# A change to a kernel

A Trainium2 kernel in Tile. Each change is traced through the code before it is run; then its result is given, and at the end why.

## The inputs

From the reference program:

~~~python
kernel_name = 'mk_prb_d1_jaxref_r2_d10c29'
_drawn_inputs = setup_inputs
def setup_inputs(seed: int=0):
    np.random.seed(seed)
    _w = jnp.asarray
    def _L0_attn_setup():
        import jax, jax.numpy as jnp
        import numpy as np
        B, S, D, H = (4, 1024, 512, 16)
        HD = D // H
        key = jax.random.key(seed)
        ks = jax.random.split(key, 5)
        s = 1.0 / np.sqrt(D)
        return {'x': jax.random.normal(ks[0], (B, S, D), dtype=jnp.float32), 'W_attn': jax.random.normal(ks[1], (D, 3 * D), dtype=jnp.float32) * s, 'b_attn': jnp.zeros((3 * D,), dtype=jnp.float32), 'W_proj': jax.random.normal(ks[2], (D, D), dtype=jnp.float32) * s, 'b_proj': jnp.zeros((D,), dtype=jnp.float32)}
    _L0_attn_in = _L0_attn_setup()
    def _L0_ffn_setup():
        import jax, jax.numpy as jnp
        import numpy as np
        BLOCK = 16
        _GRID = jnp.array([0.0, 0.5, 1.0, 1.5, 2.0, 3.0, 4.0, 6.0], dtype=jnp.float32)
        _MID = jnp.array([0.25, 0.75, 1.25, 1.75, 2.5, 3.5, 5.0], dtype=jnp.float32)
        def fp4_quant_dequant(x):
            shape = x.shape
            xb = x.reshape(shape[:-1] + (shape[-1] // BLOCK, BLOCK))
            scale = jnp.max(jnp.abs(xb), axis=-1, keepdims=True) / 6.0
            scale = jnp.maximum(scale, jnp.float32(1e-12))
            xn = xb / scale
            idx = jnp.searchsorted(_MID, jnp.abs(xn))
            q = _GRID[idx] * jnp.sign(xn) * scale
            return q.reshape(shape)
        def fp4_linear(x, w):
            xq = fp4_quant_dequant(x)
            wq = fp4_quant_dequant(w)
            return jnp.einsum('bsk,nk->bsn', xq, wq)
        key = jax.random.key(seed)
        k1, k2, k3, k4 = jax.random.split(key, 4)
        H, I = (512, 1408)
        x = jax.random.normal(k1, (4, 2048, H), dtype=jnp.float32)
        w_gate = jax.random.normal(k2, (I, H), dtype=jnp.float32) * 0.02
        w_up = jax.random.normal(k3, (I, H), dtype=jnp.float32) * 0.02
        w_down = jax.random.normal(k4, (H, I), dtype=jnp.float32) * 0.02
        return {'x': x, 'w_gate': w_gate, 'w_up': w_up, 'w_down': w_down}
    _L0_ffn_in = _L0_ffn_setup()
    _d = {'L0_attn_x': _L0_attn_in['x'], 'L0_attn_W_attn': _L0_attn_in['W_attn'], 'L0_attn_b_attn': _L0_attn_in['b_attn'], 'L0_attn_W_proj': _L0_attn_in['W_proj'], 'L0_attn_b_proj': _L0_attn_in['b_proj'], 'L0_ffn_w_gate': _L0_ffn_in['w_gate'], 'L0_ffn_w_up': _L0_ffn_in['w_up'], 'L0_ffn_w_down': _L0_ffn_in['w_down']}
    _x0 = _d['L0_attn_x']
    _d['L0_attn_x'] = jax.random.normal(jax.random.fold_in(jax.random.key(seed), 1), (8, 1024, 512), dtype=_x0.dtype)
    del _x0
    return _d
def setup_inputs(seed=0):
    import zlib
    import numpy as np
    out = dict(_drawn_inputs(seed))
    spreads = {'L0_attn_b_attn': (0.0, 0.1), 'L0_attn_b_proj': (0.0, 0.1)}
    factors = {}
    for name, (base, spread) in spreads.items():
        noise = np.random.default_rng([zlib.crc32(name.encode()), seed]).standard_normal(out[name].shape)
        drawn = base * np.exp(spread * noise) if base else spread * noise
        out[name] = jnp.asarray(drawn.astype(out[name].dtype))
    for name, factor in factors.items():
        out[name] = (out[name] * factor).astype(out[name].dtype)
    return out
~~~

## The kernel

This version passes the check below.

~~~python
from contextlib import ExitStack
import concourse.bass as bass
import concourse.tile as tile
from concourse import mybir
from concourse.masks import make_causal_mask, make_identity
from concourse._compat import with_exitstack
F32 = mybir.dt.float32
F32R = mybir.dt.float32r
BF16 = mybir.dt.bfloat16
I32 = mybir.dt.int32
AF = mybir.ActivationFunctionType
ALU = mybir.AluOpType
AX = mybir.AxisListType
PSUM = bass.MemoryType.PSUM
DRAM = bass.MemoryType.DRAM
P = 128
HEADS = 16
BLOCK = 16
EPS = 1e-5
MASKED = -1e30
@with_exitstack
def kernel_body(
    ctx: ExitStack,
    tc: tile.TileContext,
    x: bass.AP,
    w_attn: bass.AP,
    b_attn: bass.AP,
    w_proj: bass.AP,
    b_proj: bass.AP,
    w_gate: bass.AP,
    w_up: bass.AP,
    w_down: bass.AP,
    out: bass.AP,
):
    nc = tc.nc
    B, S, D = x.shape
    I = w_gate.shape[0]
    HD = D // HEADS
    NC = D // P
    NI = I // P
    NT = S // P
    QT = 2
    QW = QT * P
    HPC = P // HD
    QG = 4
    W = QG * P
    SCALE = HD**-0.5
    CW = 4 * P
    chunks = [(c, min(CW, I - c)) for c in range(0, I, CW)]
    const = ctx.enter_context(tc.tile_pool(name="const", bufs=1))
    p1 = ctx.enter_context(tc.tile_pool(name="p1", bufs=1))
    p2 = ctx.enter_context(tc.tile_pool(name="p2", bufs=2))
    p3 = ctx.enter_context(tc.tile_pool(name="p3", bufs=3))
    p4 = ctx.enter_context(tc.tile_pool(name="p4", bufs=4))
    dram = ctx.enter_context(tc.tile_pool(name="dram", bufs=2, space=DRAM))
    ps_s = ctx.enter_context(tc.tile_pool(name="ps_s", bufs=2, space=PSUM))
    ps_w = ctx.enter_context(tc.tile_pool(name="ps_w", bufs=2, space=PSUM))
    ps_g = ctx.enter_context(tc.tile_pool(name="ps_g", bufs=2, space=PSUM))
    ps_a = ctx.enter_context(tc.tile_pool(name="ps_a", bufs=1, space=PSUM))
    ident = const.tile([P, P], F32, name="ident")
    make_identity(nc, ident)
    mask = const.tile([P, P], F32, name="mask")
    make_causal_mask(nc, mask, mask_val=MASKED)
    power = const.tile([P, 1], F32, name="power")
    nc.gpsimd.memset(power, -0.5)
    ones_f = const.tile([P, P], F32, name="ones_f")
    nc.gpsimd.memset(ones_f, 1.0)
    ones = const.tile([P, P], F32R, name="ones")
    nc.vector.tensor_copy(ones, ones_f)
    shifts = []
    for k in range(2):
        sh = const.tile([P, QG, P], F32, name=f"shift{k}")
        nc.gpsimd.memset(sh, 0.0)
        shifts.append(sh)
    wp = const.tile([P, NC, D], F32, name="wp")
    bqk = const.tile([P, 2, NC], F32, name="bqk")
    bv = const.tile([P, NC], F32, name="bv")
    bp = const.tile([P, D], F32, name="bp")
    wgT = const.tile([P, NC, I], F32, name="wgT")
    wuT = const.tile([P, NC, I], F32, name="wuT")
    wdT = const.tile([P, NI, D], F32, name="wdT")
    def load_attention_weights():
        nc.sync.dma_start(out=bqk, in_=b_attn[0 : 2 * D].rearrange("(s c p) -> p s c", p=P, c=NC))
        nc.vector.tensor_scalar_mul(bqk[:, 0, :], bqk[:, 0, :], SCALE)
        nc.sync.dma_start(out=bv, in_=b_attn[2 * D : 3 * D].rearrange("(c p) -> p c", p=P))
        nc.sync.dma_start(out=bp, in_=b_proj.partition_broadcast(P))
        nc.sync.dma_start(out=wp, in_=w_proj.rearrange("(c p) f -> p c f", p=P))
    def quantised(src, w):
        nb = w // BLOCK
        blocks = lambda a: a.rearrange("p (n e) -> p n e", e=BLOCK)
        spread = lambda a: a.unsqueeze(2).broadcast_to([P, nb, BLOCK])
        scale = p4.tile([P, CW // BLOCK], F32, name="scale")[:, :nb]
        inv = p4.tile([P, CW // BLOCK], F32, name="inv")[:, :nb]
        nc.vector.tensor_reduce(scale, blocks(src), AX.X, ALU.max, apply_absolute_value=True)
        nc.vector.tensor_scalar(scale, scale, 1.0 / 6.0, 1e-12, ALU.mult, ALU.max)
        nc.vector.reciprocal(inv, scale)
        nc.vector.tensor_scalar_mul(inv, inv, 1.0 - 2.0**-24)
        xs = p2.tile([P, CW], F32, name="xs")[:, :w]
        step = p2.tile([P, CW], F32, name="step")[:, :w]
        nc.vector.tensor_tensor(blocks(xs), blocks(src), spread(inv), ALU.mult)
        nc.vector.tensor_scalar(
            step.bitcast(I32), xs.bitcast(I32), 0x7F800000, None, ALU.bitwise_and
        )
        nc.vector.tensor_scalar(step, step, 1.0, 1.5 * 2.0**22, ALU.max, ALU.mult)
        nc.vector.tensor_tensor(xs, xs, step, ALU.add)
        nc.vector.tensor_tensor(xs, xs, step, ALU.subtract)
        nc.vector.tensor_tensor(blocks(xs), blocks(xs), spread(scale), ALU.mult)
        return xs
    def transposed(dst, src, n, engine):
        pt = ps_g.tile([P, 512], F32, name="g")
        for i in range(n):
            nc.tensor.transpose(pt[:, i * P : (i + 1) * P], src[:, i * P : (i + 1) * P], ident)
        engine(dst, pt[:, : n * P].rearrange("p (n e) -> p n e", e=P))
    def quantise_weight(src, dst):
        rows, cols = src.shape
        for r in range(rows // P):
            for c in range(0, cols, CW):
                w = min(CW, cols - c)
                raw = p2.tile([P, CW], F32, name="hid")[:, :w]
                nc.sync.dma_start(out=raw, in_=src[r * P : (r + 1) * P, c : c + w])
                wq = quantised(raw, w)
                transposed(
                    dst[:, c // P : (c + w) // P, r * P : (r + 1) * P], wq, w // P, nc.scalar.copy
                )
    def prepare(b, t, xnT):
        i = t % QT
        xt = p2.tile([P, D], F32, name="xt")
        nc.sync.dma_start(out=xt, in_=x[b, t * P : (t + 1) * P, :])
        stats = p4.tile([P, 6], F32, name="stats")
        mv = p4.tile([P, 2], F32, name="mv")
        rstd = p4.tile([P, 1], F32, name="rstd")
        nc.vector.bn_stats(stats, xt)
        nc.vector.bn_aggr(mv, stats)
        nc.vector.tensor_scalar_add(rstd, mv[:, 1:2], EPS)
        nc.gpsimd.tensor_tensor(rstd, rstd, power, ALU.pow)
        xn = xt
        nc.vector.tensor_scalar(xn, xt, mv[:, 0:1], rstd, ALU.subtract, ALU.mult)
        transposed(xnT[:, :, i * P : (i + 1) * P], xn, NC, nc.scalar.copy)
        xq = quantised(xn, D)
        xqT = p1.tile([P, NC, P], F32, name="xqT")
        transposed(xqT, xq, NC, nc.scalar.copy)
        kept = dram.tile([P, NC, P], F32, name="xq_kept", bufs=NT + 4)
        nc.sync.dma_start(out=kept, in_=xqT)
        return kept
    def project(g, xnT, qk_kept, v_kept):
        wa_in = w_attn.rearrange("(c p) f -> p c f", p=P)
        def weights(col):
            wa = p2.tile([P, NC, 2 * P], F32, name="wa")
            nc.sync.dma_start(out=wa, in_=wa_in[:, :, col : col + 2 * P])
            return wa
        for s in range(2):
            for f in range(0, NC, 2):
                wa = weights(s * D + f * P)
                pq = ps_g.tile([P, 2, QW], F32, name="g")
                for j in range(2):
                    for c in range(NC):
                        nc.tensor.matmul(
                            pq[:, j, :],
                            lhsT=wa[:, c, j * P : (j + 1) * P],
                            rhs=xnT[:, c, :],
                            start=(c == 0),
                            stop=(c == NC - 1),
                        )
                full = p1.tile([P, 2, QW], F32, name="full")
                for j in range(2):
                    nc.scalar.activation(
                        full[:, j, :],
                        pq[:, j, :],
                        AF.Identity,
                        bias=bqk[:, s, f + j : f + j + 1],
                        scale=SCALE if s == 0 else 1.0,
                    )
                high = p2.tile([P, 2, QW], F32R, name="high")
                low = p2.tile([P, 2, QW], F32R, name="low")
                nc.vector.tensor_copy(high, full)
                nc.vector.tensor_tensor(low, full, high.bitcast(F32), ALU.subtract)
                for piece, part in ((0, high), (1, low)):
                    nc.sync.dma_start(
                        out=qk_kept[s, piece, f : f + 2, :, g * QW : (g + 1) * QW].rearrange("f p t -> p f t"),
                        in_=part.bitcast(F32),
                    )
        for f in range(0, NC, 2):
            wa = weights(2 * D + f * P)
            pv = ps_g.tile([P, QT, 2 * P], F32, name="g")
            for i in range(QT):
                for c in range(NC):
                    nc.tensor.matmul(
                        pv[:, i, :],
                        lhsT=xnT[:, c, i * P : (i + 1) * P],
                        rhs=wa[:, c, :],
                        start=(c == 0),
                        stop=(c == NC - 1),
                    )
            v = p1.tile([P, QT, 2 * P], F32, name="v")
            nc.scalar.copy(v, pv)
            nc.sync.dma_start(
                out=v_kept[g * QT : (g + 1) * QT, :, f * P : (f + 2) * P].rearrange("t p c -> p t c"), in_=v
            )
    def stack(pool, name, kept, pieces, f, t0):
        tl = pool.tile([P, HPC, W], F32R, name=name)
        for g, piece in enumerate(pieces):
            nc.sync.dma_start(
                out=tl.bitcast(F32)[g * HD : (g + 1) * HD],
                in_=kept[piece, f, :, t0 : t0 + W].rearrange("(r d) t -> d r t", d=HD),
            )
        return tl
    def attend(f, Q, qk_kept, v_kept, y_kept, ks, vs, sh):
        t0 = Q * W
        if Q == 0:
            ks.clear(), vs.clear()
        qs = stack(p2, "qs", qk_kept[0], (0, 0, 1, 1), f, t0)
        ks.append(stack(p3, "ks", qk_kept[1], (0, 1, 0, 1), f, t0))
        v = p3.tile([P, QG, P], F32, name="vs")
        nc.sync.dma_start(
            out=v, in_=v_kept[Q * QG : (Q + 1) * QG, :, f * P : (f + 1) * P].rearrange("t p c -> p t c")
        )
        vs.append(v)
        NH = QG * HPC
        top = p2.tile([P, 2, NH], F32, name="top")
        total = p2.tile([P, 2, NH], F32, name="total")
        for i in range(QG):
            for r in range(HPC):
                k = i * HPC + r
                for h in range(Q + 1):
                    n = W if h < Q else (i + 1) * P
                    sc = ps_s.tile([P, W], F32, name="s")
                    nc.tensor.matmul(
                        sc[:, :n],
                        lhsT=qs[:, r, i * P : (i + 1) * P],
                        rhs=ks[h][:, r, :n],
                        start=True,
                        stop=True,
                    )
                    if h == Q:
                        nc.vector.tensor_tensor(sc[:, n - P : n], sc[:, n - P : n], mask, ALU.add)
                    nc.vector.tensor_reduce(top[:, h, k : k + 1], sc[:, :n], AX.X, ALU.max, negate=True)
                    junk = p1.tile([P, W], BF16, name="junk")
                    nc.scalar.activation(
                        junk[:, :n],
                        sc[:, :n],
                        AF.Exp,
                        bias=top[:, h, k : k + 1],
                        accum_out=total[:, h, k : k + 1],
                    )
        neg = p2.tile([P, NH], F32, name="neg")
        if Q == 0:
            sums, tops = total[:, 0, :], top[:, 0, :]
        else:
            tops = p2.tile([P, NH], F32, name="tops")
            nc.vector.tensor_tensor(tops, top[:, 0, :], top[:, 1, :], ALU.min)
            less = p2.tile([P, 2, NH], F32, name="less")
            for h in range(2):
                nc.vector.tensor_tensor(less[:, h, :], tops, top[:, h, :], ALU.subtract)
            nc.scalar.activation(less, less, AF.Exp)
            nc.vector.tensor_tensor(less, less, total, ALU.mult)
            sums = p2.tile([P, NH], F32, name="sums")
            nc.vector.tensor_tensor(sums, less[:, 0, :], less[:, 1, :], ALU.add)
        logs = p2.tile([P, NH], F32, name="logs")
        nc.scalar.activation(logs, sums, AF.Ln)
        nc.vector.tensor_tensor(neg, tops, logs, ALU.subtract)
        high = p2.tile([P, NH], F32R, name="neg_high")
        nc.vector.tensor_copy(high, neg)
        sh4 = sh.rearrange("p i (r e) -> p i r e", e=HD)
        as4 = lambda a: a.rearrange("p (i r) -> p i r", r=HPC)
        nc.vector.tensor_copy(sh4[:, :, :, 0], as4(high.bitcast(F32)))
        nc.vector.tensor_tensor(sh4[:, :, :, 1], as4(neg), as4(high.bitcast(F32)), ALU.subtract)
        pt = ps_g.tile([P, W], F32, name="g")
        for i in range(QG):
            nc.tensor.transpose(pt[:, i * P : (i + 1) * P], sh[:, i, :], ident)
        shT = p2.tile([P, W], F32R, name="shT")
        nc.scalar.copy(shT, pt)
        y = ps_a.tile([P, W], F32, name="y")
        last = (Q + 1) * QG - 1
        for r0 in range(0, HPC, 2):
            for j in range(last + 1):
                h, jj = j // QG, j % QG
                q0 = jj * P if h == Q else 0
                pair = []
                for r in (r0, r0 + 1):
                    w = ps_w.tile([P, W], F32, name="w")
                    nc.tensor.matmul(
                        w[:, q0:],
                        lhsT=ones[r * HD : (r + 1) * HD, :],
                        rhs=shT[r * HD : (r + 1) * HD, q0:],
                        start=True,
                        stop=False,
                    )
                    pair.append(w)
                weights = []
                for r, w in zip((r0, r0 + 1), pair):
                    nc.tensor.matmul(
                        w[:, q0:],
                        lhsT=ks[h][:, r, jj * P : (jj + 1) * P],
                        rhs=qs[:, r, q0:],
                        start=False,
                        stop=True,
                    )
                    pr = p4.tile([P, W], F32, name="pr")
                    nc.scalar.activation(pr[:, q0:], w[:, q0:], AF.Exp)
                    if h == Q:
                        nc.gpsimd.affine_select(
                            out=pr[:, q0 : q0 + P],
                            in_=pr[:, q0 : q0 + P],
                            compare_op=ALU.is_ge,
                            fill=0.0,
                            base=0,
                            pattern=[[1, P]],
                            channel_multiplier=-1,
                        )
                    weights.append(pr)
                for r, pr in zip((r0, r0 + 1), weights):
                    nc.tensor.matmul(
                        y[r * HD : (r + 1) * HD, q0:],
                        lhsT=vs[h][:, jj, r * HD : (r + 1) * HD],
                        rhs=pr[:, q0:],
                        start=(j == 0),
                        stop=(j == last),
                        skip_group_check=True,
                    )
        ys = p1.tile([P, W], F32, name="ys")
        nc.scalar.activation(ys, y, AF.Identity, bias=bv[:, f : f + 1])
        nc.sync.dma_start(out=y_kept[f, :, t0 : t0 + W], in_=ys)
    def feed_forward(b, t, xq_kept):
        xqT = p3.tile([P, NC, P], F32, name="back")
        nc.sync.dma_start(out=xqT, in_=xq_kept)
        xr = p3.tile([P, D], F32, name="res")
        nc.sync.dma_start(out=xr, in_=x[b, t * P : (t + 1) * P, :])
        nc.gpsimd.tensor_tensor(xr, xr, bp, ALU.add)
        acc = ps_a.tile([P, D], F32, name="acc")
        for i0, w in chunks:
            gu = []
            for wT in (wgT, wuT):
                pg = ps_g.tile([P, CW], F32, name="g")
                for c in range(NC):
                    nc.tensor.matmul(
                        pg[:, :w],
                        lhsT=xqT[:, c, :],
                        rhs=wT[:, c, i0 : i0 + w],
                        start=(c == 0),
                        stop=(c == NC - 1),
                    )
                gu.append(pg)
            hid = p2.tile([P, CW], F32, name="hid")[:, :w]
            nc.scalar.activation(hid, gu[0][:, :w], AF.Silu)
            nc.vector.tensor_tensor(hid, hid, gu[1][:, :w], ALU.mult)
            hq = quantised(hid, w)
            hqT = p2.tile([P, CW // P, P], F32, name="hqT")
            transposed(hqT[:, : w // P, :], hq, w // P, nc.scalar.copy)
            for j in range(w // P):
                i = i0 // P + j
                nc.tensor.matmul(
                    acc, lhsT=hqT[:, j, :], rhs=wdT[:, i, :], start=(i == 0), stop=(i == NI - 1)
                )
        nc.vector.tensor_tensor(xr, acc, xr, ALU.add)
        kept = dram.tile([P, D], F32, name="part_kept", bufs=NT + 4)
        nc.sync.dma_start(out=kept, in_=xr)
        return kept
    def finish(b, t, y_kept, part_kept):
        yT = p3.tile([P, NC, P], F32, name="back")
        nc.sync.dma_start(out=yT, in_=y_kept[:, :, t * P : (t + 1) * P].rearrange("f p t -> p f t"))
        part = p3.tile([P, D], F32, name="res")
        nc.sync.dma_start(out=part, in_=part_kept)
        po = ps_g.tile([P, D], F32, name="g")
        for c in range(NC):
            nc.tensor.matmul(po, lhsT=yT[:, c, :], rhs=wp[:, c, :], start=(c == 0), stop=(c == NC - 1))
        nc.vector.tensor_tensor(part, po, part, ALU.add)
        nc.sync.dma_start(out=out[b, t * P : (t + 1) * P, :], in_=part)
    def kept_of_batch():
        qk = dram.tile([2, 2, NC, P, S], F32, name="qk_kept")
        v = dram.tile([NT, P, D], F32, name="v_kept")
        return qk, v, []
    def prepare_step(b, t, kept, xnTs):
        if t % QT == 0:
            xnTs.append(p1.tile([P, NC, QW], F32, name="xnT"))
        kept[2].append(prepare(b, t, xnTs[-1]))
        if t % QT == QT - 1:
            project(t // QT, xnTs[-1], kept[0], kept[1])
    load_attention_weights()
    xnTs = []
    now = kept_of_batch()
    for t in range(NT):
        prepare_step(0, t, now, xnTs)
        if t == 1:
            quantise_weight(w_gate, wgT)
            quantise_weight(w_up, wuT)
            quantise_weight(w_down, wdT)
    ks, vs = [], []
    for b in range(B):
        y_kept = dram.tile([NC, P, S], F32, name="y_kept")
        after = kept_of_batch() if b + 1 < B else None
        parts = []
        for u in range(NT):
            f, Q = u // 2, u % 2
            attend(f, Q, now[0], now[1], y_kept, ks, vs, shifts[u % 2])
            parts.append(feed_forward(b, u, now[2][u]))
            if after is not None:
                prepare_step(b + 1, u, after, xnTs)
        for t in range(NT):
            finish(b, t, y_kept, parts[t])
        now = after
_INS = [
    "L0_attn_x",
    "L0_attn_W_attn",
    "L0_attn_b_attn",
    "L0_attn_W_proj",
    "L0_attn_b_proj",
    "L0_ffn_w_gate",
    "L0_ffn_w_up",
    "L0_ffn_w_down",
]
_OUTS = [((8, 1024, 512), "float32")]
def kernel(**inputs):
    import numpy as _np
    import concourse.bacc as _bacc
    import concourse.tile as _tile
    from concourse import mybir as _mybir
    from concourse.bass_utils import run_bass_kernel_spmd as _run
    nc = _bacc.Bacc("TRN2", target_bir_lowering=False, num_devices=1)
    arrays, args = {}, []
    for name in _INS:
        a = _np.ascontiguousarray(inputs[name])
        arrays[f"in_{name}_dram"] = a
        args.append(nc.dram_tensor(f"in_{name}_dram", a.shape, _mybir.dt.from_np(a.dtype), kind="ExternalInput").ap())
    for i, (shape, dtype) in enumerate(_OUTS):
        dt = _mybir.dt.from_np(_np.dtype(dtype))
        args.append(nc.dram_tensor(f"out_{i}_dram", shape, dt, kind="ExternalOutput").ap())
    with _tile.TileContext(nc) as tc:
        kernel_body(tc, *args)
    r = _run(nc, [arrays], core_ids=[0])
    got = tuple(r.results[0][f"out_{i}_dram"] for i in range(len(_OUTS)))
    return got[0]
~~~

## The check

Each version is built for the chip and then run in the instruction-level simulator with its race detector on. The run must end, and the outputs must be finite and agree with the reference within bounds. A version can fail by a data race, a semaphore race, a deadlock, NaN or inf, wrong values, a read of memory that it has not written, or a refusal by the build. The simulator fills memory that was never written with NaN and refuses most reads of bytes that still belong to an earlier tile. Tile gives a tile its slot at its first write; tiles of one tag take their slots in the order in which the code first writes them, while other ready work may be reordered; a deadlock over slots is found when the kernel is built. The race detector takes semaphore waits and drains, with what follows from them, as order. Queue order serves between TensorE's matmuls and transposes, except in the row-tile case below; on another engine it does not order a compute instruction's write after an earlier compute instruction's read, whatever the distance. It also counts as data races, when nothing orders them, two engines on one PSUM bank and 32-partition quadrant, reads included; two matmuls from different row tiles of one tiling mode into one bank and quadrant; and two Pool instructions in which different Q7 cores both read or both write the same 16 partitions, the cores being counted from each operand's start partition. A wait on an engine's compute instruction covers its earlier compute instructions. Most reads of SBUF or PSUM bytes last written under another tensor's name are refused, padding included.

## Change 1, to the kernel above

~~~diff
--- before.py
+++ after.py
@@ -42,8 +42,13 @@
     QT = 2
     QW = QT * P
     HPC = P // HD
+    HU = 2
+    NU = HEADS // HU
+    assert NU == NT
     QG = 4
     W = QG * P
+    VW = HD + 1
+    AHEAD = 10
     SCALE = HD**-0.5
     CW = 4 * P
     chunks = [(c, min(CW, I - c)) for c in range(0, I, CW)]
@@ -52,7 +57,9 @@
     p2 = ctx.enter_context(tc.tile_pool(name="p2", bufs=2))
     p3 = ctx.enter_context(tc.tile_pool(name="p3", bufs=3))
     p4 = ctx.enter_context(tc.tile_pool(name="p4", bufs=4))
-    dram = ctx.enter_context(tc.tile_pool(name="dram", bufs=2, space=DRAM))
+    p5 = ctx.enter_context(tc.tile_pool(name="p5", bufs=5))
+    p8 = ctx.enter_context(tc.tile_pool(name="p8", bufs=8))
+    dram = ctx.enter_context(tc.tile_pool(name="dram", bufs=3, space=DRAM))
     ps_s = ctx.enter_context(tc.tile_pool(name="ps_s", bufs=2, space=PSUM))
     ps_w = ctx.enter_context(tc.tile_pool(name="ps_w", bufs=2, space=PSUM))
     ps_g = ctx.enter_context(tc.tile_pool(name="ps_g", bufs=2, space=PSUM))
@@ -63,29 +70,47 @@
     make_causal_mask(nc, mask, mask_val=MASKED)
     power = const.tile([P, 1], F32, name="power")
     nc.gpsimd.memset(power, -0.5)
-    ones_f = const.tile([P, P], F32, name="ones_f")
-    nc.gpsimd.memset(ones_f, 1.0)
-    ones = const.tile([P, P], F32R, name="ones")
-    nc.vector.tensor_copy(ones, ones_f)
-    shifts = []
+    pick_f = p1.tile([P, HPC, P], F32, name="full")
+    pick = const.tile([P, HPC, P], F32R, name="pick")
+    nc.gpsimd.memset(pick_f, 0.0)
+    for k in range(HPC):
+        nc.gpsimd.memset(pick_f[k * HD : (k + 1) * HD, k, :], 1.0)
+    nc.vector.tensor_copy(pick, pick_f)
+    shifts, v_outs = [], []
     for k in range(2):
         sh = const.tile([P, QG, P], F32, name=f"shift{k}")
         nc.gpsimd.memset(sh, 0.0)
         shifts.append(sh)
-    wp = const.tile([P, NC, D], F32, name="wp")
+        v = const.tile([P, QT, HEADS // 2, VW], F32, name=f"v{k}")
+        nc.gpsimd.memset(v, 1.0)
+        v_outs.append(v)
     bqk = const.tile([P, 2, NC], F32, name="bqk")
     bv = const.tile([P, NC], F32, name="bv")
     bp = const.tile([P, D], F32, name="bp")
     wgT = const.tile([P, NC, I], F32, name="wgT")
     wuT = const.tile([P, NC, I], F32, name="wuT")
     wdT = const.tile([P, NI, D], F32, name="wdT")
-    def load_attention_weights():
+    wa_in = w_attn.rearrange("(c p) f -> p c f", p=P)
+    wp_in = w_proj.rearrange("(c p) f -> p c f", p=P)
+    def weights(src, col):
+        wa = p2.tile([P, NC, 2 * P], F32, name="wa")
+        nc.sync.dma_start(out=wa, in_=src[:, :, col : col + 2 * P])
+        return wa
+    def load_biases():
         nc.sync.dma_start(out=bqk, in_=b_attn[0 : 2 * D].rearrange("(s c p) -> p s c", p=P, c=NC))
         nc.vector.tensor_scalar_mul(bqk[:, 0, :], bqk[:, 0, :], SCALE)
         nc.sync.dma_start(out=bv, in_=b_attn[2 * D : 3 * D].rearrange("(c p) -> p c", p=P))
         nc.sync.dma_start(out=bp, in_=b_proj.partition_broadcast(P))
-        nc.sync.dma_start(out=wp, in_=w_proj.rearrange("(c p) f -> p c f", p=P))
-    def quantised(src, w):
+        wide = p1.tile([P, NC, P], F32, name="xqT")
+        nc.vector.tensor_copy(wide, bv.unsqueeze(2).broadcast_to([P, NC, P]))
+        for half in range(2):
+            wp = weights(wp_in, half * 2 * P)
+            pb = ps_g.tile([P, 2 * P], F32, name="g")
+            for c in range(NC):
+                nc.tensor.matmul(pb, lhsT=wide[:, c, :], rhs=wp[:, c, :], start=(c == 0), stop=(c == NC - 1))
+            cols = slice(half * 2 * P, (half + 1) * 2 * P)
+            nc.vector.tensor_tensor(bp[:, cols], pb, bp[:, cols], ALU.add)
+    def quantised(src, w, xs):
         nb = w // BLOCK
         blocks = lambda a: a.rearrange("p (n e) -> p n e", e=BLOCK)
         spread = lambda a: a.unsqueeze(2).broadcast_to([P, nb, BLOCK])
@@ -95,7 +120,6 @@
         nc.vector.tensor_scalar(scale, scale, 1.0 / 6.0, 1e-12, ALU.mult, ALU.max)
         nc.vector.reciprocal(inv, scale)
         nc.vector.tensor_scalar_mul(inv, inv, 1.0 - 2.0**-24)
-        xs = p2.tile([P, CW], F32, name="xs")[:, :w]
         step = p2.tile([P, CW], F32, name="step")[:, :w]
         nc.vector.tensor_tensor(blocks(xs), blocks(src), spread(inv), ALU.mult)
         nc.vector.tensor_scalar(
@@ -118,11 +142,12 @@
                 w = min(CW, cols - c)
                 raw = p2.tile([P, CW], F32, name="hid")[:, :w]
                 nc.sync.dma_start(out=raw, in_=src[r * P : (r + 1) * P, c : c + w])
-                wq = quantised(raw, w)
+                wq = quantised(raw, w, raw)
                 transposed(
                     dst[:, c // P : (c + w) // P, r * P : (r + 1) * P], wq, w // P, nc.scalar.copy
                 )
-    def prepare(b, t, xnT):
+    def prepare(tl):
+        b, t = tl.b, tl.t
         i = t % QT
         xt = p2.tile([P, D], F32, name="xt")
         nc.sync.dma_start(out=xt, in_=x[b, t * P : (t + 1) * P, :])
@@ -135,22 +160,24 @@
         nc.gpsimd.tensor_tensor(rstd, rstd, power, ALU.pow)
         xn = xt
         nc.vector.tensor_scalar(xn, xt, mv[:, 0:1], rstd, ALU.subtract, ALU.mult)
-        transposed(xnT[:, :, i * P : (i + 1) * P], xn, NC, nc.scalar.copy)
-        xq = quantised(xn, D)
+        xq = quantised(xn, D, p1.tile([P, CW], F32, name="xs"))
+        yield 0.0
+        if i == 0:
+            tl.batch.xnT = p1.tile([P, NC, QW], F32, name="xnT")
+        transposed(tl.batch.xnT[:, :, i * P : (i + 1) * P], xn, NC, nc.scalar.copy)
+        yield 0.5
         xqT = p1.tile([P, NC, P], F32, name="xqT")
         transposed(xqT, xq, NC, nc.scalar.copy)
-        kept = dram.tile([P, NC, P], F32, name="xq_kept", bufs=NT + 4)
-        nc.sync.dma_start(out=kept, in_=xqT)
-        return kept
-    def project(g, xnT, qk_kept, v_kept):
-        wa_in = w_attn.rearrange("(c p) f -> p c f", p=P)
-        def weights(col):
-            wa = p2.tile([P, NC, 2 * P], F32, name="wa")
-            nc.sync.dma_start(out=wa, in_=wa_in[:, :, col : col + 2 * P])
-            return wa
+        tl.xq = dram.tile([P, NC, P], F32, name="xq_kept", bufs=AHEAD + 4)
+        nc.sync.dma_start(out=tl.xq, in_=xqT)
+        yield 0.5
+        if i == QT - 1:
+            yield from project(tl.batch, t // QT)
+    def project(batch, g):
+        xnT = batch.xnT
         for s in range(2):
             for f in range(0, NC, 2):
-                wa = weights(s * D + f * P)
+                wa = weights(wa_in, s * D + f * P)
                 pq = ps_g.tile([P, 2, QW], F32, name="g")
                 for j in range(2):
                     for c in range(NC):
@@ -170,17 +197,18 @@
                         bias=bqk[:, s, f + j : f + j + 1],
                         scale=SCALE if s == 0 else 1.0,
                     )
-                high = p2.tile([P, 2, QW], F32R, name="high")
-                low = p2.tile([P, 2, QW], F32R, name="low")
+                high = p1.tile([P, 2, QW], F32R, name="high")
+                low = p1.tile([P, 2, QW], F32R, name="low")
                 nc.vector.tensor_copy(high, full)
                 nc.vector.tensor_tensor(low, full, high.bitcast(F32), ALU.subtract)
                 for piece, part in ((0, high), (1, low)):
                     nc.sync.dma_start(
-                        out=qk_kept[s, piece, f : f + 2, :, g * QW : (g + 1) * QW].rearrange("f p t -> p f t"),
+                        out=batch.qk[s, piece, f : f + 2, :, g * QW : (g + 1) * QW].rearrange("f p t -> p f t"),
                         in_=part.bitcast(F32),
                     )
+                yield 3.4
         for f in range(0, NC, 2):
-            wa = weights(2 * D + f * P)
+            wa = weights(wa_in, 2 * D + f * P)
             pv = ps_g.tile([P, QT, 2 * P], F32, name="g")
             for i in range(QT):
                 for c in range(NC):
@@ -191,111 +219,113 @@
                         start=(c == 0),
                         stop=(c == NC - 1),
                     )
-            v = p1.tile([P, QT, 2 * P], F32, name="v")
-            nc.scalar.copy(v, pv)
+            v = v_outs[f // 2]
+            nc.scalar.copy(v[:, :, :, :HD], pv.rearrange("p i (h d) -> p i h d", d=HD))
+            h0 = f * HPC
             nc.sync.dma_start(
-                out=v_kept[g * QT : (g + 1) * QT, :, f * P : (f + 2) * P].rearrange("t p c -> p t c"), in_=v
+                out=batch.v[g * QT : (g + 1) * QT, :, h0 : h0 + HEADS // 2, :].rearrange("t p h e -> p t h e"),
+                in_=v,
             )
-    def stack(pool, name, kept, pieces, f, t0):
-        tl = pool.tile([P, HPC, W], F32R, name=name)
-        for g, piece in enumerate(pieces):
+            yield 3.4
+    def load_unit(un):
+        b, u = un.b, un.u
+        f, r0 = u * HU // HPC, u * HU % HPC
+        for name, s, pieces, lst in (("qs", 0, (0, 0, 1, 1), un.qs), ("ks", 1, (0, 1, 0, 1), un.ks)):
+            for h in range(2):
+                tl = p5.tile([P, HU, W], F32R, name=name)
+                for g, piece in enumerate(pieces):
+                    nc.sync.dma_start(
+                        out=tl.bitcast(F32)[g * HD : (g + 1) * HD],
+                        in_=un.batch.qk[s, piece, f, r0 * HD : (r0 + HU) * HD, h * W : (h + 1) * W].rearrange(
+                            "(r d) t -> d r t", d=HD
+                        ),
+                    )
+                lst.append(tl)
+        for h in range(2):
+            v = p5.tile([P, QG, HU, VW], F32, name="vs")
             nc.sync.dma_start(
-                out=tl.bitcast(F32)[g * HD : (g + 1) * HD],
-                in_=kept[piece, f, :, t0 : t0 + W].rearrange("(r d) t -> d r t", d=HD),
+                out=v,
+                in_=un.batch.v[h * QG : (h + 1) * QG, :, u * HU : (u + 1) * HU, :].rearrange("t p h e -> p t h e"),
             )
-        return tl
-    def attend(f, Q, qk_kept, v_kept, y_kept, ks, vs, sh):
-        t0 = Q * W
-        if Q == 0:
-            ks.clear(), vs.clear()
-        qs = stack(p2, "qs", qk_kept[0], (0, 0, 1, 1), f, t0)
-        ks.append(stack(p3, "ks", qk_kept[1], (0, 1, 0, 1), f, t0))
-        v = p3.tile([P, QG, P], F32, name="vs")
-        nc.sync.dma_start(
-            out=v, in_=v_kept[Q * QG : (Q + 1) * QG, :, f * P : (f + 1) * P].rearrange("t p c -> p t c")
-        )
-        vs.append(v)
-        NH = QG * HPC
-        top = p2.tile([P, 2, NH], F32, name="top")
-        total = p2.tile([P, 2, NH], F32, name="total")
-        for i in range(QG):
-            for r in range(HPC):
-                k = i * HPC + r
+            un.vs.append(v)
+    def maxima(un):
+        NK = NT * HU
+        neg = p2.tile([P, NK], F32, name="neg")
+        more = p2.tile([P, NK // 2], F32, name="more")
+        for t in range(NT):
+            Q, i = t // QG, t % QG
+            for r in range(HU):
+                k = t * HU + r
                 for h in range(Q + 1):
                     n = W if h < Q else (i + 1) * P
                     sc = ps_s.tile([P, W], F32, name="s")
                     nc.tensor.matmul(
                         sc[:, :n],
-                        lhsT=qs[:, r, i * P : (i + 1) * P],
-                        rhs=ks[h][:, r, :n],
+                        lhsT=un.qs[Q][:, r, i * P : (i + 1) * P],
+                        rhs=un.ks[h][:, r, :n],
                         start=True,
                         stop=True,
                     )
                     if h == Q:
                         nc.vector.tensor_tensor(sc[:, n - P : n], sc[:, n - P : n], mask, ALU.add)
-                    nc.vector.tensor_reduce(top[:, h, k : k + 1], sc[:, :n], AX.X, ALU.max, negate=True)
-                    junk = p1.tile([P, W], BF16, name="junk")
-                    nc.scalar.activation(
-                        junk[:, :n],
-                        sc[:, :n],
-                        AF.Exp,
-                        bias=top[:, h, k : k + 1],
-                        accum_out=total[:, h, k : k + 1],
-                    )
-        neg = p2.tile([P, NH], F32, name="neg")
-        if Q == 0:
-            sums, tops = total[:, 0, :], top[:, 0, :]
-        else:
-            tops = p2.tile([P, NH], F32, name="tops")
-            nc.vector.tensor_tensor(tops, top[:, 0, :], top[:, 1, :], ALU.min)
-            less = p2.tile([P, 2, NH], F32, name="less")
-            for h in range(2):
-                nc.vector.tensor_tensor(less[:, h, :], tops, top[:, h, :], ALU.subtract)
-            nc.scalar.activation(less, less, AF.Exp)
-            nc.vector.tensor_tensor(less, less, total, ALU.mult)
-            sums = p2.tile([P, NH], F32, name="sums")
-            nc.vector.tensor_tensor(sums, less[:, 0, :], less[:, 1, :], ALU.add)
-        logs = p2.tile([P, NH], F32, name="logs")
-        nc.scalar.activation(logs, sums, AF.Ln)
-        nc.vector.tensor_tensor(neg, tops, logs, ALU.subtract)
-        high = p2.tile([P, NH], F32R, name="neg_high")
+                    dst = neg[:, k : k + 1] if h == 0 else more[:, k - NK // 2 : k - NK // 2 + 1]
+                    nc.vector.tensor_reduce(dst, sc[:, :n], AX.X, ALU.max, negate=True)
+                    yield n * 0.00044
+        nc.vector.tensor_tensor(neg[:, NK // 2 :], neg[:, NK // 2 :], more, ALU.min)
+        high = p2.tile([P, NK], F32R, name="neg_high")
         nc.vector.tensor_copy(high, neg)
-        sh4 = sh.rearrange("p i (r e) -> p i r e", e=HD)
-        as4 = lambda a: a.rearrange("p (i r) -> p i r", r=HPC)
-        nc.vector.tensor_copy(sh4[:, :, :, 0], as4(high.bitcast(F32)))
-        nc.vector.tensor_tensor(sh4[:, :, :, 1], as4(neg), as4(high.bitcast(F32)), ALU.subtract)
+        sh = shifts[un.n % 2]
+        parts = sh.rearrange("p i (q r e) -> p q i r e", q=2, e=HD)
+        as_parts = lambda a: a.rearrange("p (q i r) -> p q i r", q=2, r=HU)
+        for q in range(2):
+            nc.vector.tensor_copy(parts[:, q, :, :, 0], as_parts(high.bitcast(F32))[:, q])
+            nc.vector.tensor_tensor(
+                parts[:, q, :, :, 1], as_parts(neg)[:, q], as_parts(high.bitcast(F32))[:, q], ALU.subtract
+            )
+        yield 0.0
         pt = ps_g.tile([P, W], F32, name="g")
         for i in range(QG):
             nc.tensor.transpose(pt[:, i * P : (i + 1) * P], sh[:, i, :], ident)
-        shT = p2.tile([P, W], F32R, name="shT")
-        nc.scalar.copy(shT, pt)
-        y = ps_a.tile([P, W], F32, name="y")
-        last = (Q + 1) * QG - 1
-        for r0 in range(0, HPC, 2):
+        un.shT = p2.tile([P, W], F32R, name="shT")
+        nc.scalar.copy(un.shT, pt)
+        yield 0.5
+    def weigh(un):
+        f, r0 = un.u * HU // HPC, un.u * HU % HPC
+        for Q in range(2):
+            y = ps_a.tile([P, W], F32, name="y")
+            last = (Q + 1) * QG - 1
+            waiting = []
+            def weighted():
+                spent = 0.35
+                for j, r, pr, q0 in waiting:
+                    h, jj = j // QG, j % QG
+                    nc.tensor.matmul(
+                        y[r * 2 * HD : r * 2 * HD + VW, q0:],
+                        lhsT=un.vs[h][:, jj, r, :],
+                        rhs=pr[:, q0:],
+                        start=(j == 0),
+                        stop=(j == last),
+                        skip_group_check=True,
+                    )
+                    spent += (W - q0) * 0.00088
+                return spent
             for j in range(last + 1):
                 h, jj = j // QG, j % QG
                 q0 = jj * P if h == Q else 0
-                pair = []
-                for r in (r0, r0 + 1):
+                fresh = []
+                for r in range(HU):
                     w = ps_w.tile([P, W], F32, name="w")
                     nc.tensor.matmul(
-                        w[:, q0:],
-                        lhsT=ones[r * HD : (r + 1) * HD, :],
-                        rhs=shT[r * HD : (r + 1) * HD, q0:],
-                        start=True,
-                        stop=False,
-                    )
-                    pair.append(w)
-                weights = []
-                for r, w in zip((r0, r0 + 1), pair):
+                        w[:, q0:], lhsT=pick[:, Q * HU + r, :], rhs=un.shT[:, q0:], start=True, stop=False
+                    )
                     nc.tensor.matmul(
                         w[:, q0:],
-                        lhsT=ks[h][:, r, jj * P : (jj + 1) * P],
-                        rhs=qs[:, r, q0:],
+                        lhsT=un.ks[h][:, r, jj * P : (jj + 1) * P],
+                        rhs=un.qs[Q][:, r, q0:],
                         start=False,
                         stop=True,
                     )
-                    pr = p4.tile([P, W], F32, name="pr")
+                    pr = p8.tile([P, W], F32, name="pr")
                     nc.scalar.activation(pr[:, q0:], w[:, q0:], AF.Exp)
                     if h == Q:
                         nc.gpsimd.affine_select(
@@ -307,97 +337,188 @@
                             pattern=[[1, P]],
                             channel_multiplier=-1,
                         )
-                    weights.append(pr)
-                for r, pr in zip((r0, r0 + 1), weights):
-                    nc.tensor.matmul(
-                        y[r * HD : (r + 1) * HD, q0:],
-                        lhsT=vs[h][:, jj, r * HD : (r + 1) * HD],
-                        rhs=pr[:, q0:],
-                        start=(j == 0),
-                        stop=(j == last),
-                        skip_group_check=True,
-                    )
-        ys = p1.tile([P, W], F32, name="ys")
-        nc.scalar.activation(ys, y, AF.Identity, bias=bv[:, f : f + 1])
-        nc.sync.dma_start(out=y_kept[f, :, t0 : t0 + W], in_=ys)
-    def feed_forward(b, t, xq_kept):
-        xqT = p3.tile([P, NC, P], F32, name="back")
-        nc.sync.dma_start(out=xqT, in_=xq_kept)
-        xr = p3.tile([P, D], F32, name="res")
-        nc.sync.dma_start(out=xr, in_=x[b, t * P : (t + 1) * P, :])
-        nc.gpsimd.tensor_tensor(xr, xr, bp, ALU.add)
-        acc = ps_a.tile([P, D], F32, name="acc")
-        for i0, w in chunks:
-            gu = []
-            for wT in (wgT, wuT):
-                pg = ps_g.tile([P, CW], F32, name="g")
-                for c in range(NC):
-                    nc.tensor.matmul(
-                        pg[:, :w],
-                        lhsT=xqT[:, c, :],
-                        rhs=wT[:, c, i0 : i0 + w],
-                        start=(c == 0),
-                        stop=(c == NC - 1),
-                    )
-                gu.append(pg)
-            hid = p2.tile([P, CW], F32, name="hid")[:, :w]
-            nc.scalar.activation(hid, gu[0][:, :w], AF.Silu)
-            nc.vector.tensor_tensor(hid, hid, gu[1][:, :w], ALU.mult)
-            hq = quantised(hid, w)
+                    fresh.append((j, r, pr, q0))
+                yield (W - q0) * 0.00044 * 4
+                if j % 2 == 1 and waiting:
+                    yield weighted()
+                    waiting = []
+                waiting += fresh
+            yield weighted()
+            yu = p2.tile([P, W], F32, name="yu")
+            for r in range(HU):
+                nc.scalar.copy(yu[r * 2 * HD : r * 2 * HD + VW, :], y[r * 2 * HD : r * 2 * HD + VW, :])
+            for r in range(HU):
+                rows = (r0 + r) * HD
+                nc.sync.dma_start(
+                    out=un.batch.y[f, rows : rows + HD, Q * W : (Q + 1) * W], in_=yu[r * 2 * HD : r * 2 * HD + HD, :]
+                )
+                nc.sync.dma_start(
+                    out=un.batch.sums[un.u, r : r + 1, Q * W : (Q + 1) * W],
+                    in_=yu[r * 2 * HD + HD : r * 2 * HD + VW, :],
+                )
+            yield 0.0
+        flat = HU * S // P
+        over = lambda a: a.rearrange("r (p e) -> (r p) e", e=flat)
+        z = p2.tile([P, flat], F32, name="z")
+        nc.sync.dma_start(out=z, in_=over(un.batch.sums[un.u]))
+        nc.vector.reciprocal(z, z)
+        nc.sync.dma_start(out=over(un.batch.inverses[un.u]), in_=z)
+    def network(tiles):
+        before = None
+        def down(job):
+            tl, acc, hq, i0, w = job
             hqT = p2.tile([P, CW // P, P], F32, name="hqT")
             transposed(hqT[:, : w // P, :], hq, w // P, nc.scalar.copy)
+            yield 0.5
             for j in range(w // P):
                 i = i0 // P + j
                 nc.tensor.matmul(
                     acc, lhsT=hqT[:, j, :], rhs=wdT[:, i, :], start=(i == 0), stop=(i == NI - 1)
                 )
-        nc.vector.tensor_tensor(xr, acc, xr, ALU.add)
-        kept = dram.tile([P, D], F32, name="part_kept", bufs=NT + 4)
-        nc.sync.dma_start(out=kept, in_=xr)
-        return kept
-    def finish(b, t, y_kept, part_kept):
-        yT = p3.tile([P, NC, P], F32, name="back")
-        nc.sync.dma_start(out=yT, in_=y_kept[:, :, t * P : (t + 1) * P].rearrange("f p t -> p f t"))
-        part = p3.tile([P, D], F32, name="res")
-        nc.sync.dma_start(out=part, in_=part_kept)
+                if j % 2 == 1:
+                    yield 1.7
+            if i == NI - 1:
+                nc.vector.tensor_tensor(tl.xr, acc, tl.xr, ALU.add)
+                tl.part = dram.tile([P, D], F32, name="part_kept", bufs=2 * NT + 2)
+                nc.sync.dma_start(out=tl.part, in_=tl.xr)
+            yield 0.1
+        for tl in tiles:
+            xqT = p2.tile([P, NC, P], F32, name="xqT_in")
+            nc.sync.dma_start(out=xqT, in_=tl.xq)
+            tl.xr = p2.tile([P, D], F32, name="xr")
+            nc.sync.dma_start(out=tl.xr, in_=x[tl.b, tl.t * P : (tl.t + 1) * P, :])
+            nc.gpsimd.tensor_tensor(tl.xr, tl.xr, bp, ALU.add)
+            for i0, w in chunks:
+                gu = []
+                hid = p2.tile([P, CW], F32, name="hid")[:, :w]
+                for wT in (wgT, wuT):
+                    pg = ps_g.tile([P, CW], F32, name="g")
+                    for c in range(NC):
+                        nc.tensor.matmul(
+                            pg[:, :w],
+                            lhsT=xqT[:, c, :],
+                            rhs=wT[:, c, i0 : i0 + w],
+                            start=(c == 0),
+                            stop=(c == NC - 1),
+                        )
+                        if c == 1:
+                            yield 1.7
+                    if not gu:
+                        nc.scalar.activation(hid, pg[:, :w], AF.Silu)
+                    else:
+                        nc.vector.tensor_tensor(hid, hid, pg[:, :w], ALU.mult)
+                    gu.append(pg)
+                    yield 1.7
+                hq = quantised(hid, w, hid)
+                if before is not None:
+                    yield from down(before)
+                if i0 == 0:
+                    acc = ps_a.tile([P, D], F32, name="acc")
+                before = (tl, acc, hq, i0, w)
+        yield from down(before)
+    def finish(tl):
+        t = tl.t
+        yT = p2.tile([P, NC, P], F32, name="yT")
+        nc.sync.dma_start(out=yT, in_=tl.batch.y[:, :, t * P : (t + 1) * P].rearrange("f p t -> p f t"))
+        inv = p1.tile([P, NC, P], F32, name="inv_y")
+        for r in range(HPC):
+            nc.sync.dma_start(
+                out=inv[r * HD : (r + 1) * HD],
+                in_=tl.batch.inverses.rearrange("u h t -> (u h) t")
+                .rearrange("(f r) t -> r f t", r=HPC)[r, :, t * P : (t + 1) * P]
+                .partition_broadcast(HD),
+            )
+        part = p2.tile([P, D], F32, name="part")
+        nc.sync.dma_start(out=part, in_=tl.part)
+        nc.vector.tensor_tensor(yT, yT, inv, ALU.mult)
+        yield 0.0
         po = ps_g.tile([P, D], F32, name="g")
-        for c in range(NC):
-            nc.tensor.matmul(po, lhsT=yT[:, c, :], rhs=wp[:, c, :], start=(c == 0), stop=(c == NC - 1))
+        for half in range(2):
+            cols = slice(half * 2 * P, (half + 1) * 2 * P)
+            wp = weights(wp_in, half * 2 * P)
+            for c in range(NC):
+                nc.tensor.matmul(po[:, cols], lhsT=yT[:, c, :], rhs=wp[:, c, :], start=(c == 0), stop=(c == NC - 1))
         nc.vector.tensor_tensor(part, po, part, ALU.add)
-        nc.sync.dma_start(out=out[b, t * P : (t + 1) * P, :], in_=part)
-    def kept_of_batch():
-        qk = dram.tile([2, 2, NC, P, S], F32, name="qk_kept")
-        v = dram.tile([NT, P, D], F32, name="v_kept")
-        return qk, v, []
-    def prepare_step(b, t, kept, xnTs):
-        if t % QT == 0:
-            xnTs.append(p1.tile([P, NC, QW], F32, name="xnT"))
-        kept[2].append(prepare(b, t, xnTs[-1]))
-        if t % QT == QT - 1:
-            project(t // QT, xnTs[-1], kept[0], kept[1])
-    load_attention_weights()
-    xnTs = []
-    now = kept_of_batch()
-    for t in range(NT):
-        prepare_step(0, t, now, xnTs)
-        if t == 1:
-            quantise_weight(w_gate, wgT)
-            quantise_weight(w_up, wuT)
-            quantise_weight(w_down, wdT)
-    ks, vs = [], []
-    for b in range(B):
-        y_kept = dram.tile([NC, P, S], F32, name="y_kept")
-        after = kept_of_batch() if b + 1 < B else None
-        parts = []
-        for u in range(NT):
-            f, Q = u // 2, u % 2
-            attend(f, Q, now[0], now[1], y_kept, ks, vs, shifts[u % 2])
-            parts.append(feed_forward(b, u, now[2][u]))
-            if after is not None:
-                prepare_step(b + 1, u, after, xnTs)
-        for t in range(NT):
-            finish(b, t, y_kept, parts[t])
-        now = after
+        nc.sync.dma_start(out=out[tl.b, t * P : (t + 1) * P, :], in_=part)
+        yield 3.4
+    class Batch:
+        def __init__(self):
+            self.qk = dram.tile([2, 2, NC, P, S], F32, name="qk_kept")
+            self.v = dram.tile([NT, P, HEADS, VW], F32, name="v_kept")
+            self.y = dram.tile([NC, P, S], F32, name="y_kept")
+            self.sums = dram.tile([NU, HU, S], F32, name="sums_kept")
+            self.inverses = dram.tile([NU, HU, S], F32, name="inv_kept")
+    class Tile:
+        def __init__(self, n):
+            self.n, self.b, self.t = n, n // NT, n % NT
+    class Unit:
+        def __init__(self, n):
+            self.n, self.b, self.u = n, n // NU, n % NU
+            self.qs, self.ks, self.vs = [], [], []
+    def run(step):
+        for _ in step:
+            pass
+    def merge(streams):
+        live = [[0.0, total, step] for step, total in streams]
+        while live:
+            s = min(live, key=lambda s: s[0] / s[1])
+            try:
+                s[0] += next(s[2])
+            except StopIteration:
+                live.remove(s)
+    def up_to(step, total):
+        spent = 0.0
+        while spent < total:
+            try:
+                cost = next(step)
+            except StopIteration:
+                return
+            spent += cost
+            yield cost
+    N = B * NT
+    tiles = [Tile(n) for n in range(N)]
+    units = [Unit(n) for n in range(N)]
+    batches = []
+    def begin(n):
+        tl = tiles[n]
+        if tl.t == 0:
+            batches.append(Batch())
+        tl.batch = batches[tl.b]
+        return prepare(tl)
+    load_biases()
+    manual = tc.manual_schedule(engines={mybir.EngineType.PE})
+    with manual:
+        for n in range(AHEAD):
+            run(begin(n))
+            if n == 1:
+                quantise_weight(w_gate, wgT)
+                quantise_weight(w_up, wuT)
+                quantise_weight(w_down, wdT)
+        for un in units:
+            un.batch = None
+        net = network(tiles)
+        TILE = sum(2 * (3.4 if w == CW else 2.6) + 0.6 + w // P * 0.86 for _, w in chunks)
+        units[0].batch = batches[0]
+        load_unit(units[0])
+        units[1].batch = batches[0]
+        load_unit(units[1])
+        run(maxima(units[0]))
+        for n in range(N):
+            aside = []
+            if n + 2 < N:
+                units[n + 2].batch = batches[units[n + 2].b]
+                load_unit(units[n + 2])
+            if n + AHEAD < N:
+                aside.append((begin(n + AHEAD), 21.5 if n % QT == QT - 1 else 1.0))
+            if n >= NT + 1:
+                aside.append((finish(tiles[n - NT - 1]), 3.4))
+            streams = [(weigh(units[n]), 23.0), (up_to(net, TILE), TILE)] + aside
+            if n + 1 < N:
+                streams.append((maxima(units[n + 1]), 5.0))
+            merge(streams)
+        run(net)
+        for n in range(N - NT - 1, N):
+            run(finish(tiles[n]))
 _INS = [
     "L0_attn_x",
     "L0_attn_W_attn",
~~~

### Trace

1. Hunks in order.
- Constants: `HU = 2`, `NU = 8`, `VW = 33`, `AHEAD = 10`.
- Pools: new `p5`, `p8`; `dram` bufs 3. PSUM pools unchanged, 8 banks.
- `ones` becomes `pick` [P,4,P]; `pick_f` uses tag "full"; `v0`, `v1` are const tiles set to 1.0; `wp` is removed.
- `load_biases` adds bv·W_proj into `bp` (tags "xqT", "wa", "g").
- `quantised` takes `xs`, in place for "hid".
- `prepare`, `project` become generators; "high", "low" move to p1; V is stored with 33 columns.
- `load_unit`: tags "qs", "ks", "vs" in p5, two tiles each per unit.
- `maxima`: no Exp; shifts laid out as `(q r e)`.
- `weigh`: "pr" in p8, deferred `weighted()`, y rows `r*64 : r*64+33`, DRAM `sums`, `inverses`.
- `network`: `down` deferred by one chunk.
- `finish`: multiplies by `inv`, reloads `wp` by halves.
- Driver: `manual_schedule` on PE, merged streams.

2. SBUF per partition, KiB. Tile sizes are taken unpadded except small ones at about 32 B.
- const: ident 0.5, mask 0.5, pick 2, shifts 4, v0/v1 2×2112 B = 4.125, bp 2, weights 3×22 = 66, small 0.1: 79.2.
- p1: full, xqT, xs, high, low, inv_y at 2 each = 12, xnT 4: 16.
- p2: wa 8; step, hid, xt, shT, yu, hqT, xqT_in, xr, yT, part at 4 each = 40; neg, more, neg_high, z about 0.5: 48.5.
- p4: about 1.4. p3 is unused.
- p5: qs 20, ks 20, vs 5×1056 B = 5.2: 45.2. p8: 16.
Total 206.3. In bytes: const 512+512+32+2048+4096+4224+32+32+2048+67584 = 81120; p1 16384; p2 49152+128+64+128+128 = 49600; p4 4×(128+128+96) = 1408; p5 40960+5280 = 46240; p8 16384. Sum 211136. The Trainium skill (SBUF — State Buffer) gives about 208 KiB usable. Margin about 1,700 B, before any scratch inside `make_identity` or `make_causal_mask`, whose lines are not printed. It fits narrowly.

3. Do five "qs" slots suffice? Units 0, 1 take four. `load_unit(units[2])` at n=0 gets the fifth for h=0; h=1 needs a release from unit 0. `qs[0]` of unit 0 is last read in `weigh` Q=0, `ks[0]` and `vs[0]` in Q=1. If that waiting DMA stood on the sync queue ahead of DMAs that iteration 0 needs, a cycle would form. Only PE is held in manual order; a tile gets its slot at first write and other ready work may pass. `weigh(0)` needs shT, "w", "pr", "y", "yu", none depending on unit 2. No cycle from the printed lines.

4. Tag "g", two slots, tiles held across yields. In `network`, `pg` is held across `if c == 1: yield 1.7`. Other streams allocate in that gap: `transposed`, `project`, `finish`, `maxima` each allocate "g", issue all matmuls and the evacuating read before their next yield. So in PE order: pg open in slot A, others cycle through slot B, each freed by its ACT or DVE reader. That needs slots from a free pool rather than strict rotation; slots come from the free pool at first write. Only `network` holds one open, and `down` runs inside the same generator when no pg is open. At most one open plus one transient: two slots.
Do evacuations depend on later PE work? `full` (one slot) is freed by a DVE copy and a DVE subtraction; `high`/`low` by DMAs. `po` needs `part`, loaded earlier. `wa` has two slots and every user finishes without a yield. Closed.

5. Tag "hid", two slots. Chunk k's hid is read by the transposes in `down(before)` during chunk k+1, after hid k+1 is written. Hid k+2 is first written by Silu after those transposes in PE order. Two live. Tag "acc", one slot: tile t+1 chunk 0 runs `down` of tile t's last chunk (i = 8,9,10, NI−1 = 10), which adds `acc` into `tl.xr`; the new acc is first written one chunk later. "xr": t and t+1 live, two slots. In `down` the unpacked `tl` is local, so it is the old tile.

6. Tag "pr", eight slots. Q=1: j=0 waiting 2; j=1 fresh 2, flush j0, waiting j1; j=2 waiting j1,j2; j=3 six live, flush; last `weighted()` flushes j=7. Peak six. `weighted` reads `waiting` by closure when called, before the reset. Each j is consumed once in ascending order.

7. PSUM y groups. r=0 writes partitions 0–32 (quadrants 0,1), r=1 partitions 64–96 (quadrants 2,3). The Trainium skill (PSUM — Partial Sum Buffer) states that groups in different quadrants of a bank are independent. j=0 has q0=0 for both Q, so all 512 columns are started. `yu` is written and read only on rows 0–32 and 64–96; the ACT copy starts at 0 and 64. The DMA from partition 32 and 96 reads written rows. All matmuls now contract 128 rows, so the row-tile hazard is gone. In `finish`, half 1's `start` clears bits but keeps the finished data of half 0.

8. Shifts. `neg` column k = t*2+r = (q,i,r) with q=t//4. For Q=1, h=0 writes `neg`, h=1 writes `more[k-8]`; min of negated maxima is right. Free index `(q r e)` = (q*2+r)*32+e; after the transpose that is the partition group `pick[:, Q*HU+r, :]` selects. Column i*128+p matches the query. The other groups are finite and multiplied by 0. `pick_f` memsets start at 0, 32, 64, 96, overlapping the first memset, which Tile orders; with cores counted from each start partition the four memsets touch disjoint partitions. Masked entries of Exp: shifted unmasked scores are small for these inputs, finite, then zeroed.

9. DRAM timing. Batch b+1 tiles are prepared at n = 8b−2 … 8b+5; `load_unit` of unit 8b+8 occurs at n = 8b+6, after them. `finish(tiles[n-9])` for batch 0 starts at n=9, after `weigh(7)` at n=7. `inverses`: the code after the last yield runs on the final `next`. `flat` = 16; `(r p)` with p = 64 gives 128 rows. Head = u*2+h = f*4+r matches `rows = (r0+r)*HD`. Batch b+3 is created at n = 8b+14 and writes qk, v only; y of batch b is read until n = 8b+16, and y of b+3 is first written at n = 8b+24.

10. Pace of `net`. TILE = 2×(6.8+0.6+3.44)+(5.2+0.6+2.58) = 30.06. Actual yields per tile: 3 chunks × 2 × 3.4 = 20.4; downs 0.5+3.4+0.1 = 4.0 twice, 0.5+1.7+0.1 = 2.3; total 30.7. With overshoot up to 1.7 the net advances about one tile per trip. Ahead: `tl.xq` of tile m exists from trip m−10; reaching it needs a gain of nine tiles, but the maximum gain is 64×1.06/30.7 ≈ 2.2. Behind: at most 64×0.64/30.7 ≈ 1.3 tiles, against nine of slack for `tl.part`. "xq_kept" has about 12 live; "part_kept" about 12.

11. Values. Softmax rows sum to one, so bv·W_proj in `bp` is exact; `wide[p,c,m] = bv[p,c]` gives it on every row. The ones column gives sums ≥ about 1. In-place `quantised` reads `src` for `scale` first, then elementwise at the same address. `v_outs` column 32 keeps 1.0.

12. Weighing. No certain fault follows. Remaining risks: the SBUF margin of about 1,700 B, then a slot deadlock under the fixed PE order at the sixth "qs"/"ks" tile. The riskiest new access is that load, closed by `maxima(units[n + 1])` reading it only one trip later. The forecast is a pass.

Verdict before the run: it passes the check (chance of passing: 62 in 100).

### Result

The version passed the check. It also gave the right result on a Trainium2 chip.

## Why change 1 passed

A near version read memory that it had not written, or went out of bounds:

~~~text
RuntimeError: Attempt to read data for psum tensor y_1969 (id: 112) accessed memory that's partially uninitialized
~~~

From that version to this one:

~~~diff
--- before.py
+++ after.py
@@ -346,5 +346,6 @@
             yield weighted()
             yu = p2.tile([P, W], F32, name="yu")
-            nc.scalar.copy(yu, y)
+            for r in range(HU):
+                nc.scalar.copy(yu[r * 2 * HD : r * 2 * HD + VW, :], y[r * 2 * HD : r * 2 * HD + VW, :])
             for r in range(HU):
                 rows = (r0 + r) * HD
~~~

The most fragile place is the evacuation of `y` in `weigh`. The matmuls write `y[r * 2 * HD : r * 2 * HD + VW, q0:]` with `VW` = 33. That covers partitions 0–32 for r = 0 and 64–96 for r = 1. Partitions 33–63 and 97–127, 62 in all, get no write under that tile. The copy in the `for r in range(HU)` loop uses the same slice, so it reads only those 66 rows, and the DMAs from `yu` stay inside them.

The near version's `nc.scalar.copy(yu, y)` reads all 128 partitions. Its message names `y_1969` as "partially uninitialized". It does not name the reader, but this copy is the only line that differs. The rule comes from the check: most reads of memory that a tile has not written are refused, and this copy's was.

The kernel before the change also read `y` whole, in `nc.scalar.activation(ys, y, ...)`. There four heads of 32 rows covered every partition.

The Trainium skill (PSUM — Partial Sum Buffer) says that inactive partitions of a written quadrant keep their old data. On a chip the full copy would likely move stale values into rows of `yu` that no DMA reads (not run).

The trace in hindsight. Step 7 decided it by matching written rows 0–32 and 64–96 to the copied rows. Step 12 ranked the sixth "qs" load as riskiest instead.

Step 10 is false in "nine of slack for `tl.part`". That part is written 9.0 units into the next tile, so the slack is about 7.7 tiles (9 − 1 − 9.0/30.7), still above the 1.3 lag.

Step 2 left out the unprinted `make_identity` and `make_causal_mask`. Step 3's "Only PE is held in manual order" rested on `manual_schedule`, whose lines are not printed. The pass settles both doubts: the 211136 B counted, plus any unprinted scratch, fit, and five "qs" and "ks" slots gave no deadlock.

To carry over. When a change makes matmuls write only some partitions of a PSUM tile, list the written rows and check that every later read, the evacuating copy first, uses the same slices.
